# A change to a kernel

A Trainium2 kernel in Tile. Each change is traced through the code before it is run; then its result is given, and at the end why.

## The kernel

This version passes the check below. Parts that the changes do not touch are left out, as marked.

~~~python
import math
from contextlib import ExitStack
import concourse.bass as bass
import concourse.tile as tile
from concourse import mybir
from concourse._compat import with_exitstack
from concourse.masks import make_identity
F32 = mybir.dt.float32
BF = mybir.dt.bfloat16
I32 = mybir.dt.int32
F16 = mybir.dt.float16
U8 = mybir.dt.uint8
AF = mybir.ActivationFunctionType
ALU = mybir.AluOpType
AX = mybir.AxisListType
ET = mybir.EngineType
PSUM = bass.MemoryType.PSUM
P = 128
EPS = 1e-5
ALPHA, MU = 0.01, 2.5
ZS = MU * (1.0 - ALPHA) * math.sqrt(2.0)
GC = (1.0 - ALPHA) / ZS
LIN = ALPHA / GC
# ... lines 24 to 31 stand in the diff
SIGMA = 5.8
ROW = P + 1
BIG = 2047.0
ZP = 128
ROUND = 12582912.0
NOBIN_ROW = float(1 << 17)
@with_exitstack
def gnn_kernel(
    ctx: ExitStack,
    tc: tile.TileContext,
    x: bass.AP,
    src_row: bass.AP,
    src_col: bass.AP,
    dst_col: bass.AP,
    w_col: bass.AP,
    f_t: bass.AP,
    w_in_t: bass.AP,
    w_f1_t: bass.AP,
    b_f1: bass.AP,
    w_f2_t: bass.AP,
    b_f2: bass.AP,
    w_o1_t: bass.AP,
    b_o1: bass.AP,
# ... lines 55 to 57 left out
):
    nc = tc.nc
    N, D = x.shape
    R, E = f_t.shape
    NT = E // P
    assert D == P and E % P == 0
    NB = (N + P - 1) // P
    LASTB = N - (NB - 1) * P
    def chunks(total, step):
        return [(a, min(step, total - a)) for a in range(0, total, step)]
    def bin_rows(t, b, n):
        return t[b * P:(b + n) * P, :].rearrange("(b p) f -> p b f", p=P)
    sups = chunks(NT, SUP)
    NS = len(sups)
    PER = SUP // GRP
    NG = (NT + GRP - 1) // GRP
    eps_of, left = [], NS
    for n in PARTS:
        n = min(n, left)
        if n:
            eps_of.append((NS - left, n))
            left -= n
    if left:
        eps_of[-1] = (eps_of[-1][0], eps_of[-1][1] + left)
    EPOCHS = len(eps_of)
    CAP, ZMIN = [], []
    for a, n in eps_of:
        paired = n if 0 < len(CAP) < len(eps_of) - SENT_LAST else 0
        mean = (n + WIDER * paired / EVERY) * SUP * P * P / N
        dev = SIGMA * math.sqrt((n + 2 * WIDER * paired / EVERY) * SUP * P * P / N)
        CAP.append(math.ceil((mean + dev) / P) * P)
        ZMIN.append(max(0, math.floor((n * SUP * P * P / N - dev) / ZP) * ZP) if len(ZMIN) < BUFS else 0)
    assert all(c <= CAP[k % BUFS] for k, c in enumerate(CAP)) and (EPOCHS - 1) // BUFS < GRP
    Q = [c // P for c in CAP]
    ROWS = 2 * max(Q)
    SPAN = [ROWS // q for q in Q]
    assert all(NB * c + P < NOBIN_ROW and c < BIG - 1 for c in CAP)
    const = ctx.enter_context(tc.tile_pool(name="const", bufs=1))
    dram = ctx.enter_context(tc.tile_pool(name="dram", bufs=1, space=bass.MemoryType.DRAM))
    h_dram = dram.tile([N + P, 3 * D], BF, name="h_dram")
    rel_dram = dram.tile([1, E], U8, name="rel_dram")
    SPILL = P + int(BIG) + max(CAP)
    stores = [dram.tile([NB * CAP[k] + SPILL, ROW], F32, name=f"buf{k}") for k in range(min(BUFS, EPOCHS))]
    bufs = [stores[k % BUFS][0:NB * CAP[k], :] for k in range(EPOCHS)]
    wide = [stores[k % BUFS][0:NB * CAP[k] + SPILL, :] for k in range(EPOCHS)]
    tab = dram.tile([N + P, D], F32, name="tab")
    NEWS = 20
    BATCH = 6
    STACK = 6 * R
    w_parts = dram.tile([2 * (STACK + 3), P], BF, name="w_parts")
    f_parts = dram.tile([STACK * (NS - NEWS), SUP * P], BF, name="f_parts")
    ident = const.tile([P, P], F32, name="ident")
    eps = const.tile([P, 1], F32, name="eps")
    nc.vector.memset(eps, EPS)
    ones1 = const.tile([1, P], F32, name="ones1")
    pcol = const.tile([P, 1], F32, name="pcol")
    nc.gpsimd.iota(pcol, pattern=[[0, 1]], base=0, channel_multiplier=1,
                   allow_small_or_imprecise_dtypes=True)
    prow = const.tile([P, 1], F32, name="prow")
    late = const.tile([P, 1], F32, name="late")
    nrow = const.tile([P, 1], F32, name="nrow")
    pneg = const.tile([P, 1], F32, name="pneg")
    def rows_in_thirds():
        nc.vector.tensor_scalar(prow, pcol, float(WIN), -float(WIN), op0=ALU.is_ge, op1=ALU.mult)
        nc.vector.tensor_add(prow, prow, pcol)
        nc.vector.tensor_scalar(late, pcol, float(2 * WIN), -float(WIN), op0=ALU.is_ge, op1=ALU.mult)
        nc.vector.tensor_add(prow, prow, late)
        nc.vector.tensor_scalar(nrow, prow, -1.0, None, op0=ALU.mult)
    irow = const.tile([P, P], F32, name="irow")
    nc.gpsimd.iota(irow, pattern=[[1, P]], base=0, channel_multiplier=0,
                   allow_small_or_imprecise_dtypes=True)
    make_identity(nc, ident)
    tri = const.tile([P, P], F16, name="tri")
    lift = const.tile([P, P], F32, name="lift")
    ones_h = const.tile([P, P], F16, name="ones_h")
    rest_h = const.tile([P, P], F16, name="rest_h")
    none = const.tile([P, NB], F16, name="none")
    def early_constants():
        nc.vector.memset(onesb, 1.0)
        nc.vector.memset(ones_h, 1.0)
        nc.vector.memset(none, 0.0)
        nc.vector.tensor_scalar(lift, ident, BIG, None, op0=ALU.mult)
        nc.vector.scalar_tensor_tensor(tri, irow, pcol, lift, op0=ALU.is_gt, op1=ALU.add)
        nc.vector.tensor_sub(rest_h, ones_h, tri)
        nc.vector.tensor_scalar(pneg, pcol, -1.0, None, op0=ALU.mult)
# ... lines 143 to 147 left out
    bad = const.tile([P, 5 + 2 * EPOCHS], F32, name="bad")
    lh = const.tile([P, 2, NC], F32, name="lh")
    EARLY = eps_of[-SENT_LAST][0]
    kept_tile = EARLY * SUP
    ix_kept = const.tile([P, NT - kept_tile], I32, name="ix_kept")
    kept_rows = dram.tile([P, NT - kept_tile, ROW], F32, name="kept_rows")
    hi_f = const.tile([P, NT], F32, name="hi_f")
    lo_w = const.tile([P, NT + NT % 2], BF, name="lo_b")
    lo_b = lo_w[:, 0:NT]
    w_sb = const.tile([P, NT], F32, name="w_sb")
    base_i = const.tile([1, NG], I32, name="base_i")
    agg = const.tile([P, NB * P], F32, name="agg")
    w_in = const.tile([P, P], F32, name="w_in")
    w_f1 = const.tile([P, P], F32, name="w_f1")
    w_f2 = const.tile([P, P], F32, name="w_f2")
    b2 = const.tile([P, 1], F32, name="b2")
    b1 = const.tile([P, 1], F32, name="b1")
    bz = const.tile([P, 1], F32, name="bz")
    mark = const.tile([P, GRP], F32, name="mark")
    w_o1 = const.tile([P, P], F32, name="w_o1")
    w_o2 = const.tile([P, P], F32, name="w_o2")
    bo2 = const.tile([P, P], F32, name="bo2")
    w1s = const.tile([P, P], BF, name="w1s")
    wls = const.tile([P, P], BF, name="wls")
    tri2 = const.tile([P, P], F16, name="tri2")
    both2 = const.tile([P, P], F16, name="both2")
    shift = const.tile([P, 1], F32, name="shift")
    spot = const.tile([P, 2], F32, name="spot")
    drow = const.tile([P, EPOCHS], F32, name="drow")
    CB = 2
    zero = const.tile([ZP, CB * max(c - z for c, z in zip(CAP[:BUFS], ZMIN)) * ROW // ZP], F32, name="zero")
    cleans = [(b, n) for b, n in chunks(NB - 1, CB)] + [(NB - 1, 1)]
    def clear(k, c, engine):
        b, n = cleans[c]
        if b == NB - 1:
            m = CAP[k] * ROW // ZP
            rows = bufs[k][b * CAP[k]:(b + 1) * CAP[k], :].rearrange("(p s) r -> p (s r)", p=ZP)
            for o, w in chunks(m, zero.shape[1]):
                engine.dma_start(rows[:, o:o + w], zero[:, :w])
            return None
        m = (CAP[k] - ZMIN[k]) * ROW // ZP
        rows = bufs[k][b * CAP[k]:(b + n) * CAP[k], :].rearrange("(b c) r -> b c r", c=CAP[k])[:, ZMIN[k]:, :]
        return engine.dma_start(rows.rearrange("b (p s) r -> p b (s r)", p=ZP),
                                zero[:, :n * m].rearrange("p (b m) -> p b m", b=n))
    HEAD = 4
    BY = 50
    x_sb = agg.rearrange("p (b d) -> p b d", d=D)
    mv = const.tile([P, NB, 2], F32, name="mv")
    rstd = const.tile([P, NB], F32, name="rstd")
    down = const.tile([P, NB], F32, name="down")
    def stats(pool, b):
        st = pool.tile([P, 6], F32, name="st")
        nc.vector.bn_stats(st, x_sb[:, b, :])
        nc.vector.bn_aggr(mv[:, b, :], st)
# ... lines 202 to 204 left out
    def scaled_means(a, b):
        nc.vector.reciprocal(rstd[:, a:b], rstd[:, a:b])
        nc.vector.scalar_tensor_tensor(down[:, a:b], mv[:, a:b, 0], -1.0, rstd[:, a:b], op0=ALU.mult, op1=ALU.mult)
    def rows_of_h(b, n, xn, xt, left, hs, psum):
        def normed():
            for j in range(n):
                nc.scalar.activation(xn[:, j], x_sb[:, b + j, :], AF.Identity, scale=rstd[:, b + j:b + j + 1],
                                     bias=down[:, b + j:b + j + 1])
# ... lines 213 to 236 left out
    whole = (NB - 1) // GRP * GRP
    units = [(b, n, P) for b, n in chunks(whole - GRP, GRP)]
    units += [(whole - GRP, GRP // 2, P), (whole - GRP // 2, GRP // 2, P)]
    units += [(whole + b, n, P) for b, n in chunks(NB - 1 - whole, GRP)] + [(NB - 1, 1, LASTB)]
# ... lines 241 to 252 left out
    def half(unit, po, ge):
        w = width(unit)
        nc.tensor.matmul(po[:, :w], w_o1, agg[:, unit[0] * P:unit[0] * P + w], start=True, stop=True)
        nc.scalar.activation(ge[:, :w], po[:, :w], AF.Gelu, scale=ZS / LIN, bias=bz)
    def bent(unit, po, ge, sm):
        w = width(unit)
        nc.vector.tensor_add(sm[:, :w], po[:, :w], ge[:, :w])
# ... lines 260 to 270 left out
    with tc.tile_pool(name="ld", bufs=4) as ld, \
            tc.tile_pool(name="edge", bufs=2) as edge, \
            tc.tile_pool(name="cnt", bufs=3) as cnt, \
            tc.tile_pool(name="msg", bufs=6) as msg, \
            tc.tile_pool(name="row", bufs=4) as rowp, \
            tc.tile_pool(name="ps1", bufs=1, space=PSUM) as ps1, \
# ... lines 277 to 289 left out
        def bank(name):
            banks.append(banks.pop(0))
# ... lines 292 to 295 left out
        def rounded(to, sf):
            nc.vector.tensor_scalar(to, sf, 1.0 / P, -(P - 1) / (2.0 * P), op0=ALU.mult, op1=ALU.add)
            nc.vector.tensor_scalar(to, to, ROUND, None, op0=ALU.add)
            nc.vector.tensor_scalar(to, to, -ROUND, None, op0=ALU.add)
        def head_of(c):
            a, n = c * CH, min(CH, NT - c * CH)
            s0, m = a // GRP, (n + GRP - 1) // GRP
            rw = rowp.tile([P, ROWS, ROW], F32, name="rw").rearrange("p q r -> p (q r)")
# ... lines 304 to 345 left out
            def bounded():
                most = edge.tile([1, 1], F32, name="most")
                nc.vector.tensor_reduce(most, base_f[:, :early], op=ALU.max, axis=AX.X)
                nc.vector.tensor_scalar(bad[0:1, 2:3], most, float(HEAD * P - WIN), None, op0=ALU.is_gt)
                nc.vector.tensor_scalar(base_i[:, :early], base_f[:, :early], float(HEAD * P - WIN), None, op0=ALU.min)
            def binned():
                whole_bins(hi_f[:, a + z:a + n], sf[:, z:], si[:, z:])
            def placed():
                nc.vector.scalar_tensor_tensor(lo_b[:, a + z:a + n], hi_f[:, a + z:a + n], -float(P), sf[:, z:],
                                               op0=ALU.mult, op1=ALU.add)
            return dict(fetched=fetched, based=based, spread=spread, lowered=lowered, turned=turned, written=written,
                        limits=limits, bounded=bounded, binned=binned, placed=placed)
        one = head_of(0)
# ... lines 359 to 361 left out
        h_first = const.tile([P, 1, 3, D], BF, name="h_first")
# ... lines 363 to 393 left out
        def late_loads():
            nc.sync.dma_start(w_sb[:, CH:NT], w_col[:, CH:NT])
        def later_loads():
            nc.sync.dma_start(w_o1, w_o1_t)
            nc.sync.dma_start(w_o2, w_o2_t)
            nc.sync.dma_start(b1, b_o1.rearrange("o p -> p o"))
        def last_loads():
            nc.sync.dma_start(bo2, b_o2.to_broadcast([P, P]))
        groups = [(t0 + a, g) for t0, nt in sups for a, g in chunks(nt, GRP)]
        flow, rest_of = [], list(range(EARLY, NS))
        start, gap = eps_of[1][0], (eps_of[5][0] - eps_of[1][0]) // (NS - EARLY)
        for s in range(EARLY):
            flow.append(s)
            if s >= start and (s - start) % gap == gap - 1 and rest_of:
                flow.append(rest_of.pop(0))
        flow += rest_of
        place_of = {s: i for i, s in enumerate(flow)}
        seq = [s * PER + i for s in flow for i in range(PER) if s * PER + i < NG]
        def at(p):
            return seq[p] if p < len(seq) else NG
        def sup_at(p):
            return flow[p] if p < len(flow) else NS
        epoch = [k for k, (a, n) in enumerate(eps_of) for _ in range(n)]
# ... lines 417 to 436 stand in the diff
            t0, nt = sups[s]
            e0, n = t0 * P, nt * P
            if place_of[s] >= NEWS:
                i = place_of[s] - NEWS
                whole = fbufs[(NEWS + i // 2) % NF].bitcast(BF)
                if i % 2 == 0 and i < 2 * NF:
                    nc.vector.memset(whole[96:P, :], 1.0)
                fb = whole[:, i % 2 * SUP * P:(i % 2 + 1) * SUP * P]
                r0 = (s - NEWS) * STACK
                nc.sync.dma_start(fb[0:STACK, :n], f_parts[r0:r0 + STACK, :n])
                loaded[s] = (fb,)
                targets(s)
                return
            fb = fbufs[place_of[s] % NF]
            if s > 0:
                nc.sync.dma_start(fb[0:R, :n], f_t[:, e0:e0 + n])
            loaded[s] = (fb,)
            if s > 2:
                targets(s)
        def targets(s):
            t0, nt = sups[s]
            e0, n = t0 * P, nt * P
            rb = ld.tile([P, SUP * P], U8, name="rbc", bufs=3)
            nc.sync.dma_start(rb[:, :n], rel_dram[:, e0:e0 + n].to_broadcast([P, n]))
            loaded[s] += (rb,)
            if s < FEW // SUP:
                loaded[s] += (h_first.rearrange("p b k d -> p (b k d)"),)
# ... lines 464 to 485 left out
        def s_of(g):
            return g // PER
        def tiles_of(k):
            g = eps_of[k][0] * PER
            return sum(groups[i][1] for i in range(g, min(g + eps_of[k][1] * PER, NG)))
        def bins(g):
# ... lines 492 to 494 left out
            kept = s_of(g) >= EARLY
            so = cnt.tile([P, GRP + (not kept), NB], F16, name="so_kept" if kept else "so", bufs=2 if kept else 3)
            if g in first:
                k = first[g]
                m = FEW if g == 0 else tiles_of(k)
                if s_of(g) < EARLY:
# ... lines 501 to 503 left out
                nc.vector.tensor_scalar(begins[k][1][:, :m], hi_f[:, t:t + m], float(CAP[k]), -BIG, op0=ALU.mult, op1=ALU.add)
                last[k] = none
            k = epoch[s_of(g)]
            before = last[k]
            for j in range(n):
                since = before if j == 0 else so[:, j - 1]
                if g in paired and j % 2 == 0:
                    since = none
                nc.vector.scalar_tensor_tensor(so[:, j], irow_ps[:, :NB], hi_f[:, t + j:t + j + 1],
                                               since, op0=ALU.is_equal, op1=ALU.add)
            last[k] = so[:, n - 1]
            if g in paired:
                last[k] = so[:, GRP]
                nc.vector.scalar_tensor_tensor(so[:, GRP], so[:, 1], 2.0, before, op0=ALU.mult, op1=ALU.add)
            if g in host:
                last[k] = so[:, GRP]
                if row_of.get("k") != k:
                    row_of["k"] = k
                    nc.vector.tensor_scalar(bin_row, irow_ps[:, :NB], float(CAP[k]), -BIG, op0=ALU.mult, op1=ALU.add)
                nc.vector.scalar_tensor_tensor(so[:, GRP], bin_row, left_of[host[g]][1], so[:, GRP - 1],
                                               op0=ALU.is_equal, op1=ALU.add)
# ... lines 525 to 527 left out
        def count(g):
# ... lines 529 to 531 left out
            before, so, after = bins_of.pop(g)
            pc = ps1.tile([P, GRP * P], F32, name="pc")[:, :(GRP + 1) * NB].rearrange("p (j b) -> p j b", b=NB)
            if g in paired:
                nc.tensor.matmul(pc[:, :n], tri2, so[:, :n], start=True, stop=False, skip_group_check=True)
                nc.tensor.matmul(pc[:, 1:n:2], both2, so[:, 0:n:2], start=False, stop=False, skip_group_check=True)
                nc.tensor.matmul(pc[:, :n], ones_h, before.unsqueeze(1).to_broadcast([P, n, NB]), start=False, stop=True,
                                 skip_group_check=True)
            else:
                nc.tensor.matmul(pc[:, :n], tri, so[:, :n], start=True, stop=False, skip_group_check=True)
                if n > 1:
                    nc.tensor.matmul(pc[:, 1:n], rest_h, so[:, :n - 1], start=False, stop=False, skip_group_check=True)
                nc.tensor.matmul(pc[:, 0], rest_h, before, start=False, stop=True, skip_group_check=True)
            counts[g] = pc
            if g + 1 == BY:
                pt = ps1.tile([P, GRP * P], F32, name="ph")[:, :NB]
                nc.tensor.matmul(pt, ones_h, after, start=True, stop=True)
                mm = cnt.tile([P, 2], F32, name="mm")
                nc.vector.tensor_reduce(mm[:, 0:1], pt[:, :NB - 1], op=ALU.max, axis=AX.X)
                nc.vector.tensor_scalar(bad[:, 3:4], mm[:, 0:1], float(ZMIN[0]), None, op0=ALU.is_gt)
            if g + 1 in first or g + 1 == NG:
                k = epoch[g // PER]
                pt = ps1.tile([P, GRP, P], F32, name="ph")[:, 0, :NB]
                nc.tensor.matmul(pt, ones_h, after, start=True, stop=True)
# ... lines 555 to 558 left out
                nc.vector.tensor_scalar(bad[:, i:i + 1], mm[:, 0:1], float(CAP[k]), None, op0=ALU.is_gt)
                nc.vector.tensor_scalar(bad[:, i + 1:i + 2], mm[:, 1:2], float(ZMIN[k]), None, op0=ALU.is_lt)
        def read(g):
# ... lines 562 to 565 left out
            pc = counts.pop(g)
            nc.vector.tensor_reduce(sl[:, :n], pc[:, :n], op=ALU.max, axis=AX.X)
            slots[g] = sl
        def number(g):
            if g >= NG:
                return
            (t, n), k = groups[g], epoch[g // PER]
            t0, hic = begins[k]
            if s_of(g) < EARLY:
                ix = cnt.tile([P, GRP + 1], I32, name="ix", bufs=8)
            else:
                ix = ix_kept[:, t - kept_tile:t - kept_tile + n]
            sl = slots.pop(g)
            taken[g] = ix
            if g in paired:
                key = cnt.tile([P, GRP], F32, name="key")
                nc.vector.scalar_tensor_tensor(key, sl[:, :n], BIG + CAP[k] - 2, hic[:, t - t0:t - t0 + n],
                                               op0=ALU.min, op1=ALU.add)
                keys_of[g] = key
                return
            nc.vector.scalar_tensor_tensor(ix[:, :n], sl[:, :n], BIG + CAP[k] - 1, hic[:, t - t0:t - t0 + n],
                                           op0=ALU.min, op1=ALU.add)
            if g in host:
                nc.vector.scalar_tensor_tensor(ix[:, GRP:], sl[:, GRP:], BIG + CAP[k] - 1, left_of[host[g]][1],
                                               op0=ALU.min, op1=ALU.add)
        keys_of, left_of, matched, apart_of = {}, {}, {}, {}
        def spread_keys(g):
            kt = ps1.tile([P, GRP * P], F32, name="pt")
            for j in range(2):
                nc.tensor.transpose(kt[:, j * P:(j + 1) * P], keys_of[g][:, j:j + 1].to_broadcast([P, P]), ident)
            matched[g] = kt
# ... lines 597 to 614 stand in the diff
            nc.vector.tensor_tensor(at_, spot, kt[:, 2 * P:2 * P + 2], op=ALU.subtract)
            nc.vector.tensor_tensor(pp[:, 4 * P:].rearrange("p (j e) -> p j e", j=2),
                                    irow_ps.unsqueeze(1).to_broadcast([P, 2, P]),
                                    at_.unsqueeze(2).to_broadcast([P, 2, P]), op=ALU.is_equal)
        left_at = {}
        def number_left(g):
            (po, at_), k = left_at.pop(g), epoch[s_of(g)]
            nc.vector.tensor_scalar(at_, po, NOBIN_ROW, drow[:, k:k + 1], op0=ALU.add, op1=ALU.min)
        def permute(g):
            pp, cd = matched.pop(g)[1], apart_of.pop(g)
            po = ps1.tile([P, GRP * P], F32, name="pt")
            for j in range(3):
                w = ROW + 1 if j == 2 else ROW
                for i in range(2):
                    o = (4 + i if j == 2 else 2 * i + j) * P
                    nc.tensor.matmul(po[:, j * (ROW + 1):j * (ROW + 1) + w], pp[:, o:o + P], cd[:, i, :w],
                                     start=(i == 0), stop=(i == 1))
            matched[g] = po
        def take_pairs(g):
            po, ms, k = matched.pop(g), mixed[g], epoch[s_of(g)]
            lt = cnt.tile([P, ROW + 1], F32, name="lt", bufs=2)
            at_ = cnt.tile([P, 1], F32, name="lat")
            o = 2 * (ROW + 1)
            left_at[g] = (lt[:, ROW:], at_)
            nc.scalar.activation(ms[:, 1::2, :], po[:, :o].rearrange("p (j r) -> p j r", j=2)[:, :, 0:ROW], AF.Copy)
            nc.scalar.activation(lt, po[:, o:o + ROW + 1], AF.Copy)
            left_of[g] = (lt[:, :ROW], at_)
        units_of = {}
        def new(g):
            return place_of[s_of(g)] >= NEWS
        def by_edge(g):
            return new(g) and s_of(g) < EARLY
        def hide(g):
            if g >= NG:
# ... lines 649 to 652 left out
            pu_names.append(pu_names.pop(0))
# ... lines 654 to 662 left out
        def smooth(g):
            if g >= NG:
                return
            if new(g):
                units_of.pop(g)
# ... lines 668 to 670 left out
            nc.vector.scalar_tensor_tensor(sm[:, :n], units_of.pop(g)[:, :n], LIN, hidden[g][:, :n],
                                           op0=ALU.mult, op1=ALU.add)
# ... lines 673 to 709 left out
        def weigh(g):
# ... lines 711 to 715 left out
            if not new(g):
                nc.tensor.matmul(pw[:, :n], w_f2, hidden.pop(g)[:, :n], start=True, stop=True)
                return
            ge, fb, o = hidden.pop(g), loaded[g // PER][0], g % PER * GRP * P
# ... lines 720 to 727 left out
        def mix(g):
# ... lines 729 to 731 left out
            if by_edge(g):
                t, n = groups[g]
                ms = msg.tile([P, GRP, ROW], F32, name="ms")
                pw, hg = pws.pop(g), rows_of.pop(g)
                if g in paired:
                    k = epoch[s_of(g)]
                    m, t0, hic = k // BUFS, *begins[k]
                    cd = msg.tile([P, 2, ROW + 1], F32, name="cd", bufs=2)
                    pw, hg = [v.rearrange("p (j f) -> p j f", f=P) for v in (pw, hg)]
                    nc.scalar.activation(taken[g][:, :2], keys_of[g][:, :2], AF.Copy)
                    nc.vector.tensor_tensor(cd[:, :, 0:P], pw[:, 2:], hg[:, 2:], op=ALU.mult)
                    nc.vector.tensor_tensor(ms[:, 0::2, 0:P], pw[:, :2], hg[:, :2], op=ALU.mult)
# ... lines 744 to 752 left out
                nc.vector.tensor_tensor(ms[:, :n, 0:P], pw.rearrange("p (j f) -> p j f", f=P)[:, :n],
                                        hg.rearrange("p (j f) -> p j f", f=P)[:, :n], op=ALU.mult)
# ... lines 755 to 758 left out
            if new(g):
                nc.vector.tensor_tensor(mt[:, :n], pws.pop(g)[:, :n], rows_of.pop(g)[:, :n], op=ALU.mult)
                mixed[g] = mt
                return
            nc.vector.scalar_tensor_tensor(mt[:, :n], pws.pop(g)[:, :n], b2, rows_of.pop(g)[:, :n],
                                           op0=ALU.add, op1=ALU.mult)
            mixed[g] = mt
        def turn(g):
# ... lines 767 to 770 left out
            mt = mixed.pop(g)
            for j in range(n):
                if s_of(g) < EARLY:
# ... lines 774 to 777 left out
        def send(g):
            if by_edge(g):
                scatter(g, mixed.pop(g))
                return
            t, n = groups[g]
            ms = msg.tile([P, GRP, ROW], F32, name="ms")
            places_in(g, ms)
            pt = mixed.pop(g)
            for j in range(n):
                nc.scalar.activation(ms[:, j, 0:P], pt[:, j], AF.Copy, scale=w_sb[:, t + j:t + j + 1])
            if s_of(g) >= EARLY:
# ... lines 789 to 791 left out
        def places_in(g, ms):
            t, n = groups[g]
            m = epoch[s_of(g)] // BUFS
# ... lines 795 to 798 left out
        def scatter(g, ms):
            ix = taken.pop(g)
            if g in paired:
# ... lines 802 to 806 left out
            if g in host:
                scatter_rows(g, left_of.pop(host[g])[0], ix[:, GRP:])
        def scatter_tile(g, ms, ix, j):
                scatter_rows(g, ms[:, j, :], ix[:, j:j + 1])
        def scatter_rows(g, rows, ix):
                k = epoch[g // PER]
                i = nc.gpsimd.indirect_dma_start(
                    out=(wide if g in host or g in paired else bufs)[k][:, :],
# ... lines 815 to 823 left out
        for k in range(EPOCHS):
            cs = list(range(-(-NB // SPAN[k])))
            order_of.append(cs if k < EPOCHS - 1 else cs[-1:] + cs[:-1])
# ... lines 827 to 829 left out
        def fetch(k, c):
# ... lines 831 to 834 left out
            rw = rowp.tile([P, ROWS, ROW], F32, name="rw")
            nc.sync.dma_start(rw[:, :n * Q[k]].rearrange("p (b q) r -> p b (q r)", b=n),
                              bufs[k][b * CAP[k]:(b + n) * CAP[k], :].rearrange("(b p q) r -> p b (q r)", b=n, p=P))
            rows_in[c] = rw
        def choose(k, c):
# ... lines 840 to 844 left out
            own = marks[:, k // BUFS * P:(k // BUFS + 1) * P]
            first = k == EPOCHS - 1 and c == order_of[k][1]
            for a, n in chunks(m, GRP if first else m):
                nc.vector.tensor_tensor(se[:, a:a + n], own.unsqueeze(1).to_broadcast([P, n, P]),
                                        rows_in[c][:, a:a + n, P:P + 1].to_broadcast([P, n, P]), op=ALU.is_equal)
            sel[c] = se
        def add(k, b, q):
# ... lines 852 to 862 left out
            if i == SPAN[k] - 1 or b == NB - 1:
                rows_in.pop(c), sel.pop(c)
                fetch(k, behind(k, c, AHEAD))
            if g == GRP - 1 or b == NB - 1:
# ... lines 867 to 872 left out
                if k == EPOCHS - SENT_LAST - 1:
# ... lines 874 to 877 left out
        def fold():
            dst = plain.pop(0)
            w = dst.shape[1]
            po = ps1.tile([P, GRP * P], F32, name=("pu", "ph")[len(folded) % 2])
            nc.tensor.matmul(po[:, :w], w_o1, dst, start=True, stop=True)
            nc.scalar.activation(dst, po[:, :w], AF.Copy)
# ... lines 884 to 889 left out
        def parts(upto):
            nonlocal done
            from_here = done
            while done < upto:
# ... lines 894 to 897 left out
                add(summing, b, q)
                done += 1
        LANDED = 7
        def times(k):
            if k <= EPOCHS - SENT_LAST - 1:
                return LANDED, LANDED + 1, LANDED + 2
            return (2, 3, 4) if k == EPOCHS - SENT_LAST else (1, 2, 4)
        def spilled(k):
            if k >= EPOCHS - SENT_LAST - 1:
                return 0
            return sum(min(SPAN[k], NB - c * SPAN[k]) for c in order_of[k][-AHEAD:]) * Q[k]
        LEFT = 24
        def few_places():
            nc.vector.scalar_tensor_tensor(lo_b[:, 0:FEW], hi_f[:, 0:FEW], -float(P), ssf, op0=ALU.mult, op1=ALU.add)
        def other_starts():
            m = tiles_of(0)
            nc.vector.tensor_scalar(begins[0][1][:, FEW:m], hi_f[:, FEW:m], float(CAP[0]), -BIG, op0=ALU.mult, op1=ALU.add)
# ... lines 915 to 920 left out
        def pick_tiles(g, pb, a, n):
            o = (g * GRP + a) * P
            nc.vector.tensor_scalar(onehot[0][:, o:o + n * P], pb.rearrange("p j e -> p (j e)")[:, a * P:(a + n) * P], pcol,
                                    None, op0=ALU.is_equal)
# ... lines 925 to 927 left out
        loaded[0] = (fbufs[0], None, h_first.rearrange("p b k d -> p (b k d)"))
# ... lines 929 to 932 left out
        ms = msg.tile([P, GRP, ROW], F32, name="ms")
        few = edge.tile([FEW, P], U8, name="few", bufs=1)
        rw = rowp.tile([P, ROWS, ROW], F32, name="rw")
        normed, turned, shorn, product, first_part, other_parts, first_copy, first_rest = rows_of_h(
            0, 1, *[rw[:, j * GRP:(j + 1) * GRP, 0:P] for j in range(3)], h_first,
# ... lines 938 to 946 left out
        def smooth_cut(o, w):
            nc.vector.scalar_tensor_tensor(sm[:, o:o + w], pu[:, o:o + w], LIN, ge[:, o:o + w], op0=ALU.mult, op1=ALU.add)
        def gather_cut(o, w):
            for q in range(3):
                nc.tensor.matmul(ph[:, o:o + w], h_first[:, 0, q, :], onehot[0][:, o:o + w], start=(q == 0), stop=(q == 2))
# ... lines 952 to 955 left out
        def mix_cut(o, w):
            nc.vector.scalar_tensor_tensor(mt[:, o:o + w], pw[:, o:o + w], b2, hg[:, o:o + w], op0=ALU.add, op1=ALU.mult)
# ... lines 958 to 993 left out
        nc.scalar.activation(w_f2, w_f2, AF.Copy, scale=GC)
# ... lines 995 to 1003 left out
        ix0 = taken.pop(0)
# ... lines 1005 to 1036 left out
        rw = rowp.tile([P, ROWS, ROW], F32, name="rw")
# ... lines 1038 to 1044 left out
        def output_bias():
            for m in range(1, GRP):
                nc.vector.tensor_scalar(marks[:, m * P:(m + 1) * P], irow, float(m * P), None, op0=ALU.add)
                nc.vector.memset(mark[:, m:m + 1], float(m * P))
            nc.vector.tensor_scalar(w_o1, w_o1, LIN, None, op0=ALU.mult)
            nc.vector.tensor_scalar(w_o2, w_o2, GC, None, op0=ALU.mult)
            nc.vector.tensor_scalar(bz, b1, ZS, None, op0=ALU.mult)
            nc.vector.tensor_scalar(lift, onesb, b1, LIN, op0=ALU.mult, op1=ALU.mult)
# ... lines 1053 to 1062 left out
        def old_piece(a, n):
            for b, m in chunks(n, n if a + n < NB else n - 1):
# ... lines 1065 to 1068 left out
        def rows_unit(b, n):
            rw = rowp.tile([P, ROWS, ROW], F32, name="rw")
# ... lines 1071 to 1073 left out
        loads = [lambda a=a, n=n: old_piece(HEAD + a, n) for a, n in chunks(NB - HEAD, PIECE)]
        single = [lambda b=b: stats(edge, b) for b in range(HEAD, NB)]
        steps = [one["placed"], loads.pop(0), one["limits"]]
# ... lines 1077 to 1079 left out
        steps.append(heads_of[0].pop(0))
        for c in range(1, NC):
            if loads:
                steps.append(loads.pop(0))
            if c + 1 < NC:
                steps.append(heads_of[c].pop(0))
            for f in heads_of[c - 1]:
                steps.append(f)
                if c > 1:
                    steps.append(single.pop(0))
# ... lines 1090 to 1093 left out
        units_of_rows = [named(lambda b=b, n=n: rows_unit(HEAD + b, n), range(6)) for b, n in chunks(NB - HEAD, GRP)]
# ... lines 1095 to 1100 left out
        def step():
            nonlocal taken_steps, slot, apart_by
            if opening:
                apart_by += 1
                if apart_by % 2 == 0:
                    opening.pop(0)()
# ... lines 1107 to 1112 left out
        def chores(g):
            nonlocal cleared, at_first, work, done, lo, hi, summing, spill, begun
            k = epoch[g // PER]
# ... lines 1116 to 1123 left out
            elif k + 1 < BUFS:
                past = BY if k == 0 else 0
                upto = min(len(cleans), -(-(i + 1 - past) * len(cleans) // (ng - 4 - past)))
# ... lines 1127 to 1140 left out
            if i == begins_at:
                assert done == len(work)
                summing = k - 1
                work = [(b, q) for b in range(NB) for q in range(Q[k - 1])]
                lo = hi = done = 0
                begin(k - 1)
            if i == chosen_at:
                choose(k - 1, 0)
            if i >= sums_at:
                upto = len(work) - (LEFT if k == EPOCHS - 1 else spilled(k - 1))
                lo = upto * (i - sums_at) // (ng - sums_at)
                hi = upto * (i + 1 - sums_at) // (ng - sums_at)
            return k
        def stacked_weights():
            W = rowp.tile([P, ROWS, P], F32, name="se", bufs=2).rearrange("p q r -> p (q r)")
            w1t, lin, r = [W[:, i * P:(i + 1) * P] for i in range(3)]
            three = [W[:, (3 + 2 * i) * P:(3 + 2 * i) * P + 3 * P // 2].bitcast(BF).rearrange("p (k f) -> p k f", k=3)
                     for i in range(2)]
            b2r, unit_row = W[0:1, 7 * P:8 * P], W[0:1, 8 * P:9 * P]
            got = [None]
            few_rows = 32
            stacked = [w_parts[i * (STACK + 3):(i + 1) * (STACK + 3), :] for i in range(2)]
            def for_pairs():
                nc.vector.scalar_tensor_tensor(tri2, irow_ps, pcol, tri, op0=ALU.is_gt, op1=ALU.add)
                nc.vector.tensor_scalar(both2, tri2, -1.0, 2.0, op0=ALU.mult, op1=ALU.add)
                nc.vector.memset(shift, -NOBIN_ROW)
                for i in range(2):
                    nc.vector.tensor_scalar(spot[:, i:i + 1], pcol, float(i * P), None, op0=ALU.add)
                for k in range(EPOCHS):
                    nc.vector.tensor_scalar(drow[:, k:k + 1], pcol, float(NB * CAP[k]), None, op0=ALU.add)
            def rows_of_one():
                nc.sync.dma_start(b2r, b_f2)
                nc.vector.tensor_scalar(unit_row, irow[0:1, :], float(R), None, op0=ALU.is_equal)
                nc.vector.memset(w1s, 0.0)
                nc.vector.memset(wls, 0.0)
            def flipped():
                ps = got[0] = bank("pb")
                nc.tensor.transpose(ps[:, 0, :], w_f1, ident)
                nc.scalar.activation(w1t, ps[:, 0, :], AF.Copy, scale=LIN)
            def joined():
                ps = bank("pb")
                nc.tensor.matmul(ps[:, 0, :], w1t, w_f2, start=True, stop=False)
                nc.tensor.matmul(ps[:, 0, :], unit_row, b2r, start=False, stop=True)
                nc.scalar.activation(lin, ps[:, 0, :], AF.Copy)
            def first_cut(i):
                of = (w_f1, lin)[i][:few_rows]
                nc.scalar.activation(three[i][:few_rows, 0, :], of, AF.Copy)
                nc.vector.tensor_sub(r[:few_rows], of, three[i][:few_rows, 0, :])
            def second_cut(i):
                nc.scalar.activation(three[i][:few_rows, 1, :], r[:few_rows], AF.Copy)
                nc.vector.tensor_sub(three[i][:few_rows, 2, :], r[:few_rows], three[i][:few_rows, 1, :])
                rows = stacked[i][0:STACK].rearrange("(r x) f -> r x f", x=6)
                for x, k in enumerate((0, 0, 0, 1, 1, 2)):
                    nc.sync.dma_start(rows[:, x, :], three[i][:R, k, :])
                nc.sync.dma_start(stacked[i][STACK:].rearrange("(o x) f -> o x f", o=1), three[i][R:R + 1])
            def back_in(i):
# ... lines 1197 to 1200 left out
        def splitting(s0, c, h, early_one):
            m, n = R * c, sups[s0 + c - 1][1] * P
            assert c == 1 or n == SUP * P
# ... lines 1204 to 1234 left out
        for a, b in ((NEWS, EARLY), (EARLY, NS - 1), (NS - 1, NS)):
            for o, c in chunks(b - a, BATCH):
# ... lines 1237 to 1243 left out
        assert blocks[0][0] >= 14 and blocks[1][0] >= 19, blocks[:4]
# ... lines 1245 to 1251 left out
        for p in range(len(seq)):
            g = seq[p]
            s = g // PER
            if p == (FEW // SUP - 3) * PER:
                assert not opening
# ... lines 1257 to 1265 left out
            if p >= SLACK:
                if by_edge(g) and g not in paired:
# ... lines 1268 to 1271 left out
            for f in todo.pop(p, []):
# ... lines 1273 to 1276 left out
            if at(p + 1) in paired:
# ... lines 1278 to 1283 left out
            if g in paired:
# ... lines 1285 to 1287 left out
            if at(p + 1) in paired:
# ... lines 1289 to 1316 left out
            if p == eps_of[1][0] * PER:
                assert taken_steps == COUNT
                pu_names[:] = ["pg1", "pu"]
            pick_part(at(p + 3 - (p == 0)))
            if p > SLACK and at(p - 1) in paired:
                number_left(at(p - 1))
            bins(at(p + 3))
            if at(p + 1) in paired:
                rank_left(at(p + 1))
            read(at(p + 2))
            if at(p + 1) in paired:
# ... lines 1328 to 1330 left out
            assert k == 0 or taken_steps == COUNT
        assert not todo and by_edge(seq[-1])
# ... lines 1333 to 1336 left out
                yield fbufs[n // 2][:, n % 2 * GRP * P:(n % 2 + 1) * GRP * P]
            for t in (w_sb, hi_f):
                for o in range(0, NT // (GRP * P) * (GRP * P), GRP * P):
                    yield t[:, o:o + GRP * P]
            for o in range(0, NT // 2 // (GRP * P) * (GRP * P), GRP * P):
                yield lo_w.bitcast(F32)[:, o:o + GRP * P]
            for name in ("hg", "mt", "sm", "hg", "mt", "sm"):
                wide_one = edge.tile([P, (6 if name == "mt" else GRP) * P], F32, name=name, bufs=3 if name == "sm" else 2)
                yield wide_one[:, :GRP * P]
        places = homes()
        rows_got = []
        def old(n):
            if n < len(wanted):
                xr = next(places).rearrange("p (b d) -> p b d", b=GRP)
                old_rows(wanted[n], xr, nc.sync)
                rows_got.append((wanted[n], xr))
        def biased(n):
            if 0 <= n < len(wanted):
                with_bias(*rows_got[n], nc.vector)
        back = {}
        def refill(g):
            if g < NG:
                t, n = groups[g]
# ... lines 1360 to 1366 stand in the diff
        nc.vector.tensor_reduce(least_met, sums, op=ALU.min, axis=AX.X)
        i = 4 + 2 * EPOCHS
        nc.vector.tensor_scalar(bad[:, i:i + 1], least_met, float(P), None, op0=ALU.is_lt)
        ends = const.tile([P, 2], F32, name="ends")
        nc.vector.tensor_reduce(ends[:, 0:1], lh[:, 0], op=ALU.min, axis=AX.X)
        nc.vector.tensor_reduce(ends[:, 1:2], lh[:, 1], op=ALU.max, axis=AX.X)
        nc.vector.tensor_scalar(bad[:, 0:1], ends[:, 0:1], 0.0, None, op0=ALU.is_lt)
        nc.vector.tensor_scalar(bad[:, 1:2], ends[:, 1:2], float(WIN - 1), None, op0=ALU.is_gt)
        bs = const.tile([P, 1], F32, name="bs")
        nc.vector.tensor_reduce(bs, bad, op=ALU.add, axis=AX.X)
        pn = ps1.tile([P, GRP * P], F32, name="pc")[:, 0:1]
        nc.tensor.matmul(pn, onesb, bs, start=True, stop=True)
        nbad = const.tile([P, 1], I32, name="nbad")
        nc.vector.tensor_copy(nbad, pn)
        g1 = EARLY * PER
        for g in range(g1, g1 + 4):
            refill(g)
        for g in range(g1, NG):
            refill(g + 4)
            k = chores(g)
            scatter(g, back.pop(g))
            parts(hi)
            if g - g1 >= 2:
                old(g - g1 - 2)
            biased(g - g1 - 10)
        k = EPOCHS - 1
        parts(len(work))
        flag = nc.values_load(nbad[0:1, 0:1], min_val=0, max_val=P * 64)
        assert Q[k] == 1 and ROWS >= 3 * GRP
        thirds = {"rw": {}, "se": {}}
        own = marks[:, k // BUFS * P:(k // BUFS + 1) * P]
        latest = {}
        def third(name, i, shape):
            if i % 3 == 0:
                latest[name] = rowp.tile(shape, F32, name=name, **({"bufs": 2} if name == "se" else {}))
            return latest[name][:, i % 3 * GRP:i % 3 * GRP + units[i][1]]
        def fetch_unit(i):
            if i < len(units):
                b, n, _ = units[i]
                rw = thirds["rw"][i] = third("rw", i, [P, ROWS, ROW])
                nc.sync.dma_start(rw, bufs[k][b * CAP[k]:(b + n) * CAP[k], :].rearrange("(b p) r -> p b r", p=P))
        def choose_unit(i):
            if i < len(units):
                n, rw = units[i][1], thirds["rw"][i]
                se = thirds["se"][i] = third("se", i, [P, ROWS, P])
                nc.vector.tensor_tensor(se, own.unsqueeze(1).to_broadcast([P, n, P]),
                                        rw[:, :, P:P + 1].to_broadcast([P, n, P]), op=ALU.is_equal)
        def part_of(unit):
            return agg[:, unit[0] * P:unit[0] * P + width(unit)]
        def summed_up(i):
            n, rw, se = units[i][1], thirds["rw"].pop(i), thirds["se"].pop(i)
# ... lines 1418 to 1429 left out
        def rest_unit(i):
            if 0 <= i < len(units):
                out_of[i] = ps1.tile([P, GRP, P], F32, name=("pu", "ph", "pw", "pt")[i % 4])
                rest(units[i], bent_of.pop(i), out_of[i])
        def store_unit(i):
            if not 0 <= i < len(units):
                return
            py, (was, xr), unit = out_of.pop(i), rows_got.pop(0), units[i]
            assert was == unit
            ys = msg.tile([P, GRP, ROW], F32, name="ms")[:, :, 0:P]
# ... lines 1440 to 1466 left out
    with tc.If(flag > 0):
        with tc.tile_pool(name="gl", bufs=1) as gl, tc.tile_pool(name="gps", bufs=1, space=PSUM) as gps:
            zt = gl.tile([P, D], F32, name="zt")
            nc.vector.memset(zt, 0.0)
            for b, n in chunks(N + P, P):
# ... lines 1472 to 1475 left out
            nc.vector.tensor_scalar(drop, pcol, float(N), None, op0=ALU.add)
            before = gl.tile([P, P], F32, name="before")
            nc.vector.tensor_scalar(before, irow, pcol, None, op0=ALU.is_lt)
            fb = gl.tile([R + 1, P], F32, name="gfb")
            nc.vector.memset(fb, 1.0)
            with tc.For_i(0, NT, 1) as t:
# ... lines 1482 to 1498 left out
                nc.vector.tensor_scalar(dg, ident, sc, None, op0=ALU.mult)
# ... lines 1500 to 1502 left out
                nc.vector.tensor_scalar(sel, pr, sc, wc, op0=ALU.is_equal, op1=ALU.mult)
                dup = gl.tile([P, 1], F32, name="dup")
                junk = gl.tile([P, P], F32, name="junk")
                nc.vector.scalar_tensor_tensor(junk, pr, sc, before, op0=ALU.is_equal,
                                               op1=ALU.mult, accum_out=dup)
# ... lines 1508 to 1512 left out
                nc.vector.scalar_tensor_tensor(sm, pu, LIN, ge, op0=ALU.mult, op1=ALU.add)
# ... lines 1514 to 1524 left out
                nc.vector.scalar_tensor_tensor(df, dup, 1.0, df, op0=ALU.min, op1=ALU.mult)
                ix = gl.tile([P, 1], I32, name="gix")
                nc.vector.tensor_add(ix, df, sc)
                nc.gpsimd.indirect_dma_start(
                    out=tab[:, :], out_offset=bass.IndirectOffsetOnAxis(ap=ix[:, 0:1], axis=0),
                    in_=su, in_offset=None, compute_op=ALU.add)
            for b, n in chunks(NB, GRP):
# ... lines 1532 to 1539 left out
        with tc.tile_pool(name="gfin", bufs=1) as fin, tc.tile_pool(name="gfps", bufs=1, space=PSUM) as fps:
            for unit in units:
                xr, ys = fin.tile([P, GRP, P], F32, name="xr"), fin.tile([P, GRP, P], F32, name="ys")
                ge, sm = fin.tile([P, GRP * P], F32, name="fge"), fin.tile([P, GRP * P], F32, name="fsm")
                po, py = fps.tile([P, GRP * P], F32, name="gpo"), fps.tile([P, GRP, P], F32, name="gpy")
                old_rows(unit, xr, nc.scalar)
                with_bias(unit, xr, nc.vector)
                half(unit, po, ge)
                bent(unit, po, ge, sm)
# ... lines 1549 to 1575 left out
def kernel(**inputs):
# ... lines 1577 to 1580 left out
    args = [nc.dram_tensor(k, v.shape, mybir.dt.from_np(v.dtype), kind="ExternalInput").ap()
            for k, v in arrays.items()]
    args.append(nc.dram_tensor("out_0", arrays["in_x"].shape, F32, kind="ExternalOutput").ap())
# ... lines 1584 to 1587 left out
~~~

## The check

Each version is built for the chip and then run in the instruction-level simulator with its race detector on. The run must end, and the outputs must be finite and agree with the reference within bounds. A version can fail by a data race, a semaphore race, a deadlock, NaN or inf, wrong values, a read of memory that it has not written, or a refusal by the build. The simulator fills memory that was never written with NaN and refuses most reads of bytes that still belong to an earlier tile. Tile gives a tile its slot at its first write; tiles of one tag take their slots in the order in which the code first writes them, while other ready work may be reordered; a deadlock over slots is found when the kernel is built.

## Change 1, to the kernel above

~~~diff
--- before.py
+++ after.py
@@ -24,8 +24,8 @@
 SUP = 8
 GRP = 4
 WIN = 42
-PARTS = (56, 56, 56, 56, 46, 36, 36, 26, 16, 7)
-EVERY = 4
+PARTS = (59, 55, 55, 55, 45, 45, 35, 19, 16, 7)
+EVERY = 3
 WIDER = 0.17
 SENT_LAST = 2
 BUFS = 3
@@ -417,20 +417,23 @@
         first = {a * PER: k for k, (a, n) in enumerate(eps_of)}
         loaded, onehot, bins_of, slots, hidden, taken = {}, {}, {}, {}, {}, {}
         paired, host, wanting, since_pair = {}, {}, [], 0
-        met = h_first.rearrange("p b k d -> p (b k d)").bitcast(F16)
+        met_in = [h_first.rearrange("p b k d -> p (b k d)").bitcast(F16), down.bitcast(F16)]
+        in_first = met_in[0].shape[1] // 2
+        def met_of(i):
+            return met_in[i // in_first][:, 2 * (i % in_first):2 * (i % in_first) + 2]
         ends_of = [(a + n) * PER - 1 for a, n in eps_of]
         for p, g in enumerate(seq):
             if g // PER >= EARLY:
                 continue
             since_pair += 1
-            if wanting and p >= wanting[0][0] + 5:
+            if wanting and p >= wanting[0][0] + 4:
                 host[g] = wanting.pop(0)[1]
                 assert epoch[g // PER] == epoch[host[g] // PER]
             elif since_pair >= EVERY and epoch[g // PER] and g + 10 < ends_of[epoch[g // PER]]:
                 paired[g] = len(paired)
                 wanting.append((p, g))
                 since_pair = 0
-        assert not wanting and 2 * len(paired) <= met.shape[1]
+        assert not wanting and 2 * len(paired) <= sum(m.shape[1] for m in met_in)
         def load(s):
             if s >= NS:
                 return
@@ -597,18 +600,18 @@
         def match(g):
             kt, key = matched[g], keys_of.pop(g)
             pp = edge.tile([P, 6 * P], F32, name="mt", bufs=2)
-            o = 2 * paired[g]
+            met = met_of(paired[g])
             for i in range(2):
                 nc.vector.scalar_tensor_tensor(pp[:, i * 2 * P:(i + 1) * 2 * P].rearrange("p (j e) -> p j e", j=2),
                                                kt[:, :2 * P].rearrange("p (j e) -> p j e", j=2), key[:, 2 + i:3 + i],
                                                onesb.unsqueeze(1).to_broadcast([P, 2, P]),
-                                               op0=ALU.is_equal, op1=ALU.mult, accum_out=met[:, o + i:o + i + 1])
+                                               op0=ALU.is_equal, op1=ALU.mult, accum_out=met[:, i:i + 1])
             matched[g] = (kt, pp)
         def rank_left(g):
-            kt, i = matched[g][0], 2 * paired[g]
+            kt, met = matched[g][0], met_of(paired[g])
             at_ = kt[:, 2 * P:2 * P + 2]
-            nc.tensor.matmul(at_, tri, met[:, i:i + 2], start=True, stop=False, skip_group_check=True)
-            nc.tensor.matmul(at_[:, 1:2], ones_h, met[:, i:i + 1], start=False, stop=True, skip_group_check=True)
+            nc.tensor.matmul(at_, tri, met, start=True, stop=False, skip_group_check=True)
+            nc.tensor.matmul(at_[:, 1:2], ones_h, met[:, 0:1], start=False, stop=True, skip_group_check=True)
         def place_left(g):
             kt, pp = matched[g]
             at_ = cnt.tile([P, 2], F32, name="at")
@@ -1360,7 +1363,9 @@
                 back[g] = msg.tile([P, GRP, ROW], F32, name="ms")
                 nc.sync.dma_start(back[g][:, :n, :], kept_rows[:, t - kept_tile:t - kept_tile + n, :])
         few_met = ps1.tile([P, GRP * P], F32, name="pc")[:, :2 * len(paired)]
-        nc.tensor.matmul(few_met, ones_h, met[:, :2 * len(paired)], start=True, stop=True)
+        for i, n in chunks(len(paired), in_first):
+            nc.tensor.matmul(few_met[:, 2 * i:2 * (i + n)], ones_h, met_in[i // in_first][:, :2 * n], start=True, stop=True,
+                             skip_group_check=True)
         sums = mv.rearrange("p b s -> p (b s)")[:, :len(paired)]
         nc.vector.tensor_reduce(sums, few_met.rearrange("p (g i) -> p g i", i=2), op=ALU.add, axis=AX.X)
         least_met = const.tile([P, 1], F32, name="least_met")
~~~

### Trace

1. Hunks in order.
 - Constants: `PARTS` is re-cut and `EVERY` goes 4 to 3. This moves `eps_of`, `CAP`, `Q`, `SPAN` and the number of paired groups.
 - `met` becomes `met_in`, two F16 views over `h_first` and `down`, with `met_of`.
 - The wait before hosting goes from `+ 5` to `+ 4`, and the assert bound grows.
 - `match` and `rank_left` address a two-column view (SBUF, with bank tag `pt`).
 - The final count over `met` becomes a loop of matmuls into `few_met` (PSUM tag `pc`), read into `sums` over `mv`.

2. Sizes. Old `PARTS` sums to 391 and the new one does too (59+165+90+35+19+16+7), so the epoch table fits the same NS if NS is 391; both have 10 epochs and `EARLY` = 391-23 = 368. N is not printed, but the passing code bounds it. `assert Q[k] == 1` for the last epoch needs x + 5.8·sqrt(x) ≤ 128 with x = 7·131072/N, so N ≥ about 11900 and NB ≥ 93. The slice `pc[:, :(GRP + 1) * NB]` of 512 columns, used as five planes, gives NB ≤ 102.

3. Do the `CAP` asserts hold? With N = 12500 as a sample, one SUP adds 10.486 rows per bin. Epoch 0: 618.7+144.3 = 763, giving 768. Epochs 1 to 3: 55·1.0567·10.486 = 609.4, plus 5.8·sqrt(642) = 147, is 756, giving 768. Epochs 4 and 5: 631.5 gives 640. Then 505 gives 512, 297 gives 384, 243 gives 256, 123 gives 128. Each is ≤ `CAP[k % BUFS]`, all are below BIG-1, and Q = 6,6,6,6,5,5,4,3,2,1. `ROWS` is 12, meeting `ROWS >= 3 * GRP`. ZMIN is 384 for the three buffers; old figures also give 768 and 384, so `zero` and `rw` do not grow. That closes the space of `zero` and `rw` for this sample.

4. Could a reused store expose unwritten rows? Store 0 takes CAP 768, 768, 512, 128; store 1 takes 768, 640, 384; store 2 takes 768, 640, 256. Each later layout is a prefix of a region that was cleared or filled, with `mark` telling epochs apart. A bin exceeding its capacity, or one other than the last falling below ZMIN, raises `bad` and takes the fallback. Closed for the printed lines.

5. How many pairs? A group is paired if `g + 10 < ends_of[...]`, so within an epoch of n SUPs the index is at most 2n-12. One every 3 gives at most floor((2n-12)/3)+1. For n=55: 33 each, 99 in all. For 45: 27 each, 54. For 35: 20. For 19: 9. The total is at most 182; interleaved later groups can only delay a pair. In the old version the same count is 26·3+21+16·2+11 = 142.

6. Does 182 fit everywhere? `in_first` = 384//2 = 192, so every pair lies in the `h_first` view and `down` is never written through this path. `few_met` takes 364 of 512 columns. `sums` is a slice of `mv`, which has 2·NB columns: at least 186 by step 2, and 196 for NB = 98. So 182 fits. The suspicion that `sums` is cut shorter than its input closes, with little margin at the lower bound.

7. Even if the second view were used, is it sound? `down` is [P, NB] F32 and its F16 view has 2·NB columns. Its printed readers are the bias in `normed`, in the opening work, which the assert on `taken_steps` at the end of epoch 0 finishes before pairs begin. Tile would order the accesses. `met_of` slices are two columns, and 192 is an exact boundary.

8. Final matmul loop. `chunks(182, 192)` gives one trip, (0,182): output `few_met[:, 0:364]`, moving `met_in[0][:, :364]`, `start=True, stop=True`. This is the old single matmul plus `skip_group_check`. Had there been a second trip, its `start` would clear has_written bits, not data, as the Trainium skill's PSUM page says, and the columns are disjoint. Both columns of each pair are written by the `accum_out` in `match` for i = 0,1. The operand pair is F16 by F16, so it is legal.

9. `rank_left`: `at_` is `kt[:, 2P:2P+2]`; the first matmul takes `met` (two columns), the second adds `met[:, 0:1]` into column 1. The indices equal old `met[:, i:i+2]` and `met[:, i:i+1]`. No meaning changes.

10. Is the host early by one? `bins(g)` for a host reads `left_of[host[g]][1]`, filled by `number_left`. In the main loop, `number_left(at(p - 1))` stands before `bins(at(p + 3))`. With the pair at place q, `number_left` runs in trip q+1, and that trip bins place q+4. A host at q+4 is therefore traced directly after its row numbers are written. A wait of 3 would have read too soon; 4 is the smallest legal value. Both are Vector writes and reads of one tile, which Tile orders. This closes.

11. Denser pairs: is there slot trouble? First trips: pairs at relative places 0, 3, 6 and hosts at 4, 7. `lt` has 2 buffers, so the pair at 6 reuses the slot of pair 0, whose host was at 4. With two later groups at places 4 and 5, hosts fall at 6 and 7 and the next pair at 8. With them at 3 and 4, the host takes place 5 and the pair slides to 6. In every case the old `lt` owner's host precedes the third pair by at least two places. The exact trip of the host's `scatter` is left out; that scatter does not depend on the newer `lt`, so no printed edge makes a cycle. `lat`, `key` and `at` have 3 buffers, `mt` and `cd` 2, with a lifetime of about a trip or two.

12. Do hosts stay in their epoch? The last pair has index ≤ 2n-12 and its host comes within about 6 places, so the epoch assert and `not wanting` hold. In the PSUM tag `pt`, `kt` then `po` of one pair finish in trip q, while the next pair's `spread_keys` belongs to about q+2.

13. `chores` is largely left out. Epoch 7 now has 38 early groups and must sum 98·4 parts less those that `spilled` leaves for the next epoch; `hi` reaches `upto` by its last trip whatever the length. `gap` remains 210//23 = 9, and all 23 later SUPs are placed by s = 265. The opening has 59 SUPs instead of 56, which leaves its steps more trips before the COUNT assert.

14. Weighing: the riskiest new access is the host's read of row numbers one trip earlier, closed by `number_left(at(p - 1))` standing before `bins(at(p + 3))`. The second is `sums` in `mv`, 182 against at least 186 columns. No printed line fails, so a pass is expected; what remains is scheduling in unprinted lines.

Verdict before the run: it passes the check (chance of passing: 79 in 100).

### Result

The version failed with a data race.

~~~text
RaceCondition: Single-core race (core 0)
WRITE(buf1_63) without proper synchronization with prior op WRITE(buf1_63) that updates DMASW0_49 to 1216, but this WRITE only waited on DMASW0_49 >= 1200. Both are SDMA packets (numbered per (queue, engine) ring, over the whole run, in the order their producers registered them): prior is packet #600 on SWDGE queue 0 (qPoolDynamic) engine 10; current is packet #605 on SWDGE queue 0 (qPoolDynamic) engine 8: different SDMA engines of one queue, and nothing but a waited semaphore orders packets across engines. Remedy: wait the earlier DMA's semaphore before issuing the later one, or keep every pa [cut]
Prior Instruction I-12322 :  PL DMACopy wait:S[DVE_49]>=1717 out=[dt.float32@buf1_63_set:[[129, 78207], [1, 129]]] in=[dt.float32@lt_12005_set:[[130, 128], [1, 129]], dt.int32@ix_12249_set+4:[[5, 128], [1, 1]], R[Pool_last_index_12320]] queue=qPoolDynamic mode=Copy oob_is_err=True cce_op=AluOpType.bypass single_packet=False ant_dge_precooked=False  update:S[DMASW0_49]+=16
Current Instruction I-12519 :  PL DMACopy wait:S[DVE_49]>=1743 out=[dt.float32@buf1_63_set:[[129, 78207], [1, 129]]] in=[dt.float32@lt_12274_set:[[130, 128], [1, 129]], dt.int32@ix_12437_set+4:[[5, 128], [1, 1]], R[Pool_last_index_12517]] queue=qPoolDynamic mode=Copy oob_is_err=True cce_op=AluOpType.bypass single_packet=False ant_dge_precooked=False  update:S[DMASW5_49]+=16
Current Instruction Traceback:
  File
~~~

## Trying a fix

The message sets two transfers of left-over rows (`lt`, column 4 of `ix`) against each other in `buf1`. The prior one is packet #600, `DMASW0_49` to 1216; the current one, packet #605, waited for 1200. Empty rows of such a tile go past the bins, at `drow` plus a running count, so successive hosts can hit the same rows. The waited value lies eight transfers before #600, so likely only transfers at least eight back are complete. With `+ 4` and `EVERY = 3`, epoch 1 has pairs at places 33 and 36; places 38 and 39 are later groups, so hosts fall at 37 and 40, with only 40's four tiles between their left-over rows: distance 5. A pair between hosts likely gives 7. The old spacing left an ordinary group, distance 9. Hosts need that group; spacing them keeps the DRAM layout.

~~~diff
--- before.py
+++ after.py
@@ -417,5 +417,5 @@
         first = {a * PER: k for k, (a, n) in enumerate(eps_of)}
         loaded, onehot, bins_of, slots, hidden, taken = {}, {}, {}, {}, {}, {}
-        paired, host, wanting, since_pair = {}, {}, [], 0
+        paired, host, wanting, since_pair, plain_since = {}, {}, [], 0, 1
         met_in = [h_first.rearrange("p b k d -> p (b k d)").bitcast(F16), down.bitcast(F16)]
         in_first = met_in[0].shape[1] // 2
@@ -427,11 +427,15 @@
                 continue
             since_pair += 1
-            if wanting and p >= wanting[0][0] + 4:
+            ready = bool(wanting) and p >= wanting[0][0] + 4
+            if ready and plain_since > 0:
+                plain_since = 0
                 host[g] = wanting.pop(0)[1]
                 assert epoch[g // PER] == epoch[host[g] // PER]
-            elif since_pair >= EVERY and epoch[g // PER] and g + 10 < ends_of[epoch[g // PER]]:
+            elif not ready and since_pair >= EVERY and epoch[g // PER] and g + 10 < ends_of[epoch[g // PER]]:
                 paired[g] = len(paired)
                 wanting.append((p, g))
                 since_pair = 0
+            else:
+                plain_since += 1
         assert not wanting and 2 * len(paired) <= sum(m.shape[1] for m in met_in)
         def load(s):
~~~

Every two hosts now have an early group of four ordinary scatters between them, so their left-over transfers are at least nine apart, as in the version that passed. A blocked host takes the next early place, and no pair is formed meanwhile, so `lt` never needs a third slot. Pairs can only become fewer, so `few_met` and `sums` still fit. The risk is a second race or a capacity fault hidden behind this one. Chance of passing: 74 in 100.

The patched version failed with a data race.

~~~text
RaceCondition: Single-core race (core 0)
WRITE(buf1_63) without proper synchronization with prior op WRITE(buf1_63) that updates DMASW2_49 to 1552, but this WRITE only waited on DMASW2_49 >= 1536. Both are SDMA packets (numbered per (queue, engine) ring, over the whole run, in the order their producers registered them): prior is packet #770 on SWDGE queue 0 (qPoolDynamic) engine 10; current is packet #775 on SWDGE queue 0 (qPoolDynamic) engine 8: different SDMA engines of one queue, and nothing but a waited semaphore orders packets across engines. Remedy: wait the earlier DMA's semaphore before issuing the later one, or keep every pa [cut]
[cut]
~~~

### A second try, on top of the first

The first pair of packets is gone, but the fault is not: the first patch fell short. Packets #770 and #775 race in `buf1`, again five transfers apart. In traced order, left-over transfers now stand at least nine apart, so likely ready left-over transfers change places with tile scatters, and this spacing of groups does not bound the distance at nine. The message is cut, so that these are left-over rows is inferred from the equal distance and engines 10 and 8. The shared bytes are those of empty rows: `drow` gives row `NB * CAP[k] + p`, to which `number` adds the fullest bin's count, so row p of one host meets row p minus the growth of the next. One repair is to separate these targets. Alternating pairs get empty rows 2 * P apart; the count grows far less between neighbours, and SPILL has the room.

~~~diff
--- before.py
+++ after.py
@@ -174,5 +174,5 @@
     shift = const.tile([P, 1], F32, name="shift")
     spot = const.tile([P, 2], F32, name="spot")
-    drow = const.tile([P, EPOCHS], F32, name="drow")
+    drow = const.tile([P, 2 * (EPOCHS - SENT_LAST - 1)], F32, name="drow")
     CB = 2
     zero = const.tile([ZP, CB * max(c - z for c, z in zip(CAP[:BUFS], ZMIN)) * ROW // ZP], F32, name="zero")
@@ -627,5 +627,6 @@
         def number_left(g):
             (po, at_), k = left_at.pop(g), epoch[s_of(g)]
-            nc.vector.tensor_scalar(at_, po, NOBIN_ROW, drow[:, k:k + 1], op0=ALU.add, op1=ALU.min)
+            i = 2 * (k - 1) + paired[g] % 2
+            nc.vector.tensor_scalar(at_, po, NOBIN_ROW, drow[:, i:i + 1], op0=ALU.add, op1=ALU.min)
         def permute(g):
             pp, cd = matched.pop(g)[1], apart_of.pop(g)
@@ -1174,6 +1175,8 @@
                 for i in range(2):
                     nc.vector.tensor_scalar(spot[:, i:i + 1], pcol, float(i * P), None, op0=ALU.add)
-                for k in range(EPOCHS):
-                    nc.vector.tensor_scalar(drow[:, k:k + 1], pcol, float(NB * CAP[k]), None, op0=ALU.add)
+                for k in range(1, EPOCHS - SENT_LAST):
+                    for i in range(2):
+                        o = 2 * (k - 1) + i
+                        nc.vector.tensor_scalar(drow[:, o:o + 1], pcol, float(NB * CAP[k] + i * 2 * P), None, op0=ALU.add)
             def rows_of_one():
                 nc.sync.dma_start(b2r, b_f2)
~~~

Neighbouring hosts now send empty rows to ranges of 128 rows, 256 apart, less the count's growth, so their bytes cannot meet whatever the order; equal parities are two hosts apart. The highest row is NB * CAP + CAP + 383, inside SPILL, and below NOBIN_ROW, so the minimum still works. `drow` grows by 16 bytes per partition. Risks are a reader of `drow` in a left-out line, and a race that is not between empty rows. Chance of passing: 66 in 100.

The patched version passed the check.

The pass confirms that separating empty rows ends the report, hence a cure; it was not run on a chip. The reordering was guessed from left-out lines. The retained spacing gives up some pair density. "inside SPILL" is false for clamped counts: `BIG + CAP[k] - 1` plus 383 can pass the end of `wide`, so SPILL should grow by 2 * P. "their bytes cannot meet whatever the order" holds only for spread-out bins: once the fullest bin grows by 129 rows or more from a host of odd parity to the next host, the two ranges of 128 rows can meet again.

## Why change 1 failed

Only a waited completion orders writes across SDMA engines, as the message and the Trainium skill's DMA page say. Different bytes need no such order, and the last patch supplies them: `paired[g] % 2` gives consecutive hosts different empty rows. Alternate hosts share a range, but `lt` has `bufs=2`, so its new write follows the earlier scatter. Why Tile itself put no wait between two scatters into one store is not shown: lines 815 to 823, the rest of `scatter_rows`, are left out.

Wider spacing, letting other waits cover the earlier scatter, is likely what protected the passing kernel. The first try shows that spacing by place, at `EVERY = 3`, is not enough.

On a chip, likely checker only: the colliding rows lie at or above `NB * CAP[k]`, while `fetch` and `fetch_unit` read below it and each store's later `CAP` is no larger.

The trace in hindsight. Step 11 examined host density only for slots: "no printed edge makes a cycle". It asked whether `lt` could deadlock, not whether two host scatters write the same DRAM rows without order. Step 4 treated store rows only as possibly unwritten, and no step examined the value that `number_left` takes from `drow`. Step 11 even found a case with hosts at neighbouring places, 6 and 7, and drew nothing from it for their scatters.

The printed lines sufficed for the suspicion: `drow[:, k:k + 1]` is one base per epoch, `wide` exposes a spill area to every host, and `lt` has two buffers, so its reuse orders only every second host. Step 14 ranked a read that Tile orders as "the riskiest new access", above indirect writes closer together.

The recounts hold: 182 and 142 pairs as upper bounds, the `CAP` list, and `gap` = 9 for the 23 later SUPs. With NB = 98, `mv` has 196 columns. Exactly why the old spacing escaped is not shown, and the first try's result warns against counting places as scatter distance.

To carry over. When a change makes indirect scatters more frequent, work out where their dropped rows land and which completion wait separates two scatters sharing that area; here the two-buffer source tile `lt` orders only every second one. Where the dropped rows are moved, size the spill area for the clamped index, not only the usual one.
